# A change to a kernel

A Trainium2 kernel in Tile. Each change is traced through the code before it is run; then its result is given, and at the end why.

## The reference

~~~python
import numpy as np
import jax
import jax.numpy as jnp
def _softmax(x, axis=-1):
    return jax.nn.softmax(x, axis=axis)
def _gelu(x):
    return jax.nn.gelu(x, approximate=True)
def _silu(x):
    return jax.nn.silu(x)
def _sigmoid(x):
    return jax.nn.sigmoid(x)
def _layernorm(x, axis=-1, eps=1e-5):
    m = jnp.mean(x, axis=axis, keepdims=True)
    v = jnp.var(x, axis=axis, keepdims=True)
    return (x - m) / jnp.sqrt(v + eps)
def _scatter_add(tgt, idx, src, axis=0):
    return tgt.at[idx].add(src)
def _segment_sum(src, seg, n):
    return jax.ops.segment_sum(src, seg, n)
kernel_name = 'mk_adj_resnorm_d2_adj_256_4917a7'
def setup_inputs(seed: int = 0):
    np.random.seed(seed)
    _w = jnp.asarray
    def _rec_inputs():
        import jax
        import jax.numpy as jnp
        _gk = jax.random.key(seed)
        x = -0.0002928 + 1 * jax.random.normal(jax.random.fold_in(_gk, 1), (8, 2048, 256), jnp.float32)
        _a = jax.random.bernoulli(jax.random.fold_in(_gk, 2), 0.00390625, (2048, 2048))
        _a = jnp.logical_or(_a, jnp.swapaxes(_a, -1, -2))
        _a = jnp.logical_or(_a, jnp.eye(2048, dtype=bool))
        adj = _a.astype(jnp.int32)
        return x, adj
    x, adj = _rec_inputs()
    def _L0_gnn_setup():
        import jax, jax.numpy as jnp
        import numpy as np
        ALPHA = 0.2
        NEG_INF = -1000000000000.0
        key = jax.random.key(seed)
        k1, k2, k3, k4, k5 = jax.random.split(key, 5)
        B, N, C_in, C_out = (8, 2048, 256, 256)
        inp = jax.random.normal(k1, (B, N, C_in), dtype=jnp.float32)
        adj = jax.random.randint(k2, (N, N), 0, 2, dtype=jnp.int32)
        limit = 1.414 * np.sqrt(6.0 / (C_in + C_out))
        W1 = jax.random.uniform(k3, (C_in, C_out), jnp.float32, -limit, limit)
        W2 = jax.random.uniform(k4, (C_in, C_out), jnp.float32, -limit, limit)
        W3 = jax.random.uniform(k5, (C_in, C_out), jnp.float32, -limit, limit)
        return {'inp': inp, 'adj': adj, 'W1': W1, 'W2': W2, 'W3': W3}
    _L0_gnn_all = _L0_gnn_setup()
    _L0_gnn_in = {k: v for k, v in _L0_gnn_all.items() if k in ('W1', 'W2', 'W3', )}
    del _L0_gnn_all
    def _L1_gnn_setup():
        import jax, jax.numpy as jnp
        import numpy as np
        IN_DIM = 256
        OUT_DIM = 64
        NUM_HEADS = 4
        ALPHA = 0.2
        NEG_INF = -9000000000000000.0
        key = jax.random.key(seed)
        k1, k2, k3, k4 = jax.random.split(key, 4)
        B, N = (4, 2048)
        h = jax.random.normal(k1, (B, N, IN_DIM), dtype=jnp.float32)
        adj = jax.random.randint(k2, (N, N), 0, 2, dtype=jnp.int32)
        W = jax.random.normal(k3, (IN_DIM, NUM_HEADS * OUT_DIM), dtype=jnp.float32) * (1.0 / np.sqrt(IN_DIM))
        a = jax.random.normal(k4, (2 * OUT_DIM,), dtype=jnp.float32) * (1.0 / np.sqrt(2 * OUT_DIM))
        return {'h': h, 'adj': adj, 'W': W, 'a': a}
    _L1_gnn_all = _L1_gnn_setup()
    _L1_gnn_in = {k: v for k, v in _L1_gnn_all.items() if k in ('W', 'a', )}
    del _L1_gnn_all
    return {
        "x": x,
        "adj": adj,
        "L0_gnn_W1": _L0_gnn_in["W1"],
        "L0_gnn_W2": _L0_gnn_in["W2"],
        "L0_gnn_W3": _L0_gnn_in["W3"],
        "L1_gnn_W": _L1_gnn_in["W"],
        "L1_gnn_a": _L1_gnn_in["a"],
    }
def reference(x, adj, L0_gnn_W1, L0_gnn_W2, L0_gnn_W3, L1_gnn_W, L1_gnn_a):
    import jax
    import jax.numpy as jnp
    def _L0_gnn_ref(inp, adj, W1, W2, W3):
        import jax, jax.numpy as jnp
        import numpy as np
        ALPHA = 0.2
        NEG_INF = -1000000000000.0
        h1 = jnp.einsum('bnc,cd->bnd', inp, W1)
        h2 = jnp.einsum('bnc,cd->bnd', inp, W2)
        h3 = jnp.einsum('bnc,cd->bnd', inp, W3)
        e = jnp.einsum('bnd,bmd->bnm', h1, h2)
        e = jax.nn.leaky_relu(e, ALPHA)
        e = jnp.where(adj[None, :, :] > 0, e, NEG_INF)
        attention = jax.nn.softmax(e, axis=-1)
        h_prime = jnp.einsum('bnm,bmd->bnd', attention, h3)
        return jax.nn.relu(h_prime)
    def _L1_gnn_ref(h, adj, W, a):
        import jax, jax.numpy as jnp
        import numpy as np
        IN_DIM = 256
        OUT_DIM = 64
        NUM_HEADS = 4
        ALPHA = 0.2
        NEG_INF = -9000000000000000.0
        B, N, _ = h.shape
        H, D = (NUM_HEADS, OUT_DIM)
        q = (h @ W).reshape(B, N, H, D)
        a_src, a_dst = (a[:D], a[D:])
        e_src = jnp.einsum('bnhd,d->bnh', q, a_src)
        e_dst = jnp.einsum('bnhd,d->bnh', q, a_dst)
        e = e_src[:, :, None, :] + e_dst[:, None, :, :]
        e = jnp.where(e >= 0, e, ALPHA * e)
        mask = (adj > 0)[None, :, :, None]
        e = jnp.where(mask, e, NEG_INF)
        attn = jax.nn.softmax(e, axis=2)
        h_prime = jnp.einsum('bijh,bjhd->bihd', attn, q)
        return jax.nn.elu(h_prime.reshape(B, N, H * D))
    x = _layernorm(x + _L0_gnn_ref(x, adj, L0_gnn_W1, L0_gnn_W2, L0_gnn_W3), axis=-1)
    x = _layernorm(x + _L1_gnn_ref(x, adj, L1_gnn_W, L1_gnn_a), axis=-1)
    return x
_drawn_inputs = setup_inputs
def setup_inputs(seed=0):
    import zlib
    import numpy as np
    out = dict(_drawn_inputs(seed))
    spreads = {}
    factors = {}
    for name, (base, spread) in spreads.items():
        noise = np.random.default_rng([zlib.crc32(name.encode()), seed]).standard_normal(out[name].shape)
        drawn = base * np.exp(spread * noise) if base else spread * noise
        out[name] = jnp.asarray(drawn.astype(out[name].dtype))
    for name, factor in factors.items():
        out[name] = (out[name] * factor).astype(out[name].dtype)
    return out
~~~

## The kernel

This version passes the check below. Parts that the changes do not touch are left out, as marked.

~~~python
import math
from collections import deque
from contextlib import ExitStack
import concourse.bass as bass
import concourse.tile as tile
from concourse import mybir
from concourse.bass import ts
from concourse.masks import make_identity
from concourse._compat import with_exitstack
F32 = mybir.dt.float32
BF16 = mybir.dt.bfloat16
I32 = mybir.dt.int32
I16 = mybir.dt.int16
I8 = mybir.dt.int8
AF = mybir.ActivationFunctionType
ALU = mybir.AluOpType
AX = mybir.AxisListType
PSUM = bass.MemoryType.PSUM
AT = bass.IndirectOffsetOnAxis
P = 128
ALPHA = 0.2
EPS = 1e-5
H = 4
D = 64
MASKED = -127.0
DOWN = 2.0**-60
UP = 2.0**60
LOWEST = -3.0e38
SLOTS = (38, 24, 23, 21, 20, 19, 19, 18, 17, 17, 16, 15, 15, 14, 13, 12)
CHUNK = 2
RING = 16
LEAD = 5
LATE = 6
SHARE = 5
FAR = float(2**16)
class Weights:
    def __init__(self, nc, const, tmp, ps_tile, w1, w2, w3, wq, a, C, tag):
        KC = C // P
        self.ident = const.tile([P, P], F32, tag="ident", name=f"{tag}ident")
        make_identity(nc, self.ident)
        self.mhalf = const.tile([P, 1], F32, tag="mhalf", name=f"{tag}mhalf")
        nc.gpsimd.memset(self.mhalf, -0.5)
        self.roots = const.tile([P, 2], F32, tag="roots", name=f"{tag}roots")
        nc.gpsimd.memset(self.roots[:, 0:1], EPS)
        nc.gpsimd.memset(self.roots[:, 1:2], -math.log(2.0) / 3.0)
        self.w3 = const.tile([P, KC, C], F32, tag="w3", name=f"{tag}w3_sb")
        self.wqs = const.tile([P, KC, C + 2 * H], F32, tag="wqs", name=f"{tag}wqs")
        self.A = const.tile([P, KC, C], F32, tag="A", name=f"{tag}A")
        a_bc = const.tile([P, 2 * D], F32, tag="a_bc", name=f"{tag}a_bc")
        w12 = tmp.tile([P, 2, KC, C], F32, tag="t", name=f"{tag}w12")
        for t, src in ((w12[:, 0], w1), (w12[:, 1], w2), (self.w3, w3)):
            nc.scalar.dma_start(t, src.rearrange("(k p) d -> p k d", p=P))
        nc.scalar.dma_start(self.wqs[:, :, :C], wq.rearrange("(k p) d -> p k d", p=P))
        nc.scalar.dma_start(a_bc, a.rearrange("(o d) -> o d", o=1).to_broadcast([P, 2 * D]))
        self.given = w12, a_bc
        self.of = nc, tmp, ps_tile, C, tag
    def products(self):
        nc, tmp, ps_tile, C, tag = self.of
        w12, a_bc = self.given
        KC = C // P
        wT = tmp.tile([P, 2, KC, C], F32, tag="t", name=f"{tag}wT")
        for i in range(2):
            pt = ps_tile(f"{tag}ps_w{i}")
            ptv = pt[:, : KC * C].rearrange("p (k d) -> p k d", k=KC)
            for kd in range(KC):
                for kc in range(KC):
                    nc.tensor.transpose(
                        ptv[:, kd, ts(kc, P)], w12[:, i, kc, ts(kd, P)], self.ident
                    )
            nc.vector.tensor_copy(wT[:, i], ptv)
        pa = ps_tile(f"{tag}ps_A")
        for kc in range(KC):
            for kd in range(KC):
                nc.tensor.matmul(
                    pa[:, ts(kc, C)],
                    lhsT=wT[:, 0, kd, ts(kc, P)],
                    rhs=wT[:, 1, kd, :],
                    start=(kd == 0),
                    stop=(kd == KC - 1),
                )
        nc.vector.tensor_copy(self.A, pa[:, : KC * C].rearrange("p (k d) -> p k d", k=KC))
        for k in range(KC):
            for j in range(2):
                prod = tmp.tile([P, H, D], F32, tag="t", name=f"{tag}wa_{k}_{j}")
                nc.vector.tensor_tensor(
                    prod,
                    self.wqs[:, k, :C].rearrange("p (h d) -> p h d", h=H),
                    a_bc[:, ts(j, D)].unsqueeze(1).to_broadcast([P, H, D]),
                    ALU.mult,
                )
                nc.vector.tensor_reduce(
                    self.wqs[:, k, C + (1 - j) * H : C + (2 - j) * H], prod, AX.X, ALU.add
                )
    def rows_of(self, nc, const, j, C):
        self.wd = const.tile([P, C // P, P], F32, tag="wd", name="wd")
        nc.gpsimd.memset(self.wd, 0.0)
        for k in range(C // P):
            nc.vector.tensor_copy(
                self.wd[:, k, :].rearrange("p (h r) -> p h r", h=H)[:, :, 0],
                self.wqs[:, k, C + (1 - j) * H : C + (2 - j) * H],
            )
# ... lines 102 to 114 left out
):
    nc = tc.nc
    B, N, C = x.shape
    NT = N // P
    KC = C // P
    HB = B // 2
    HC = HB * C
    HG = HB * H
    HW = HC // 2
    CD = C + H
    QW = 2 * CD
    offs = [sum(SLOTS[:t]) for t in range(NT)]
    total = sum(SLOTS)
    const = ctx.enter_context(tc.tile_pool(name="const", bufs=1))
    ring = ctx.enter_context(tc.tile_pool(name="ring", bufs=RING))
    xop = ctx.enter_context(tc.tile_pool(name="xown", bufs=2))
    xrp = ctx.enter_context(tc.tile_pool(name="xres", bufs=3))
    gp = ctx.enter_context(tc.tile_pool(name="g", bufs=2))
    wp = ctx.enter_context(tc.tile_pool(name="wide", bufs=4))
    qp = ctx.enter_context(tc.tile_pool(name="q", bufs=1))
    hsp = ctx.enter_context(tc.tile_pool(name="hs", bufs=2))
    ep = ctx.enter_context(tc.tile_pool(name="e", bufs=3))
    sp = ctx.enter_context(tc.tile_pool(name="small", bufs=4))
    ps = ctx.enter_context(tc.tile_pool(name="ps", bufs=4, space=PSUM))
    psa = ctx.enter_context(tc.tile_pool(name="psa", bufs=4, space=PSUM))
    def ps_tile(name):
        return ps.tile([P, 512], F32, tag="ps", name=name)
    def acc_tile(name):
        return psa.tile([P, 512], F32, tag="acc", name=name)
    def ring_tile(name):
        return ring.tile([P, CHUNK * 2 * QW], F32, tag="ring", name=name)
    def wide_tile(name):
        return wp.tile([P, 2 * QW], F32, tag="t", name=name)
    def gather(dst, table, index):
        nc.gpsimd.indirect_dma_start(
            out=dst, out_offset=None, in_=table, in_offset=AT(ap=index, axis=0),
            bounds_check=table.shape[0] - 1, oob_is_err=False,
        )
    def scatter(group, table, index, src):
        nc.gpsimd.engine_nop()
        ins = nc.gpsimd.indirect_dma_start(
            out=table, out_offset=AT(ap=index, axis=0), in_=src, in_offset=None
        )
        tc.declare_no_dep(ins.ins, group=group, reason="no row is written twice")
        tc.add_to_no_dep_group(group, ins.ins)
    xg = [tc.dram_tile([N, HC], F32, name=f"xg_{h}") for h in range(2)]
    edges = tc.dram_tile([N, N], F32, name="edges")
    x1s = [tc.dram_tile([N, HC], F32, name=f"x1s_{h}") for h in range(2)]
# ... lines 163 to 171 left out
    for it in range(NT):
        r = ring_tile(f"adj_{it}")
        nc.sync.dma_start(r[:, :N].bitcast(I32), adj[ts(it, P), :])
        adjs.append(r)
    count = xrp.tile([P, N], I16, tag="xr", name="count")
    nc.gpsimd.iota(count, pattern=[[1, N]], base=1, channel_multiplier=0)
    ids = const.tile([P, NT], F32, tag="ids", name="ids")
# ... lines 179 to 181 left out
    meta = hsp.tile([P, NT, 8], F32, tag="hs", name="meta")
    nc.gpsimd.memset(meta, 0.0)
    cap = const.tile([P, NT], F32, tag="cap", name="cap")
# ... lines 185 to 187 left out
    ones = const.tile([P, P], F32, tag="ones", name="ones")
    nc.gpsimd.memset(ones, 1.0)
    deg = const.tile([P, NT], F32, tag="deg", name="deg")
    junk = hsp.tile([P, N], BF16, tag="hs", name="junk")
    def numbered(v):
        nc.vector.scalar_tensor_tensor(v, v.bitcast(I32), 0.0, count, ALU.is_gt, ALU.mult)
    for it in range(NT):
        v = adjs[it][:, :N]
        numbered(v)
        nc.scalar.activation(junk, v, AF.Sign, accum_out=deg[:, it : it + 1])
        nc.sync.dma_start(edges[ts(it, P), :], v)
        if it == 5:
            for b in range(HB):
                nc.sync.dma_start(xg[0][:, ts(b, C)], x[b])
    key = const.tile([P, NT], F32, tag="key", name="key")
    nc.vector.scalar_tensor_tensor(key, deg, float(N), ids, ALU.mult, ALU.subtract)
    nkey = const.tile([P, NT], F32, tag="nkey", name="nkey")
# ... lines 205 to 217 left out
    rank = const.tile([P, NT], F32, tag="rank", name="rank")
    ranki = const.tile([P, NT], I32, tag="ranki", name="ranki")
    sign = const.tile([P, NT // 2], F32, tag="sign", name="sign")
# ... lines 221 to 243 left out
    ranked = const.tile([P, 2, NT], F32, tag="ranked", name="ranked")
# ... lines 245 to 250 left out
    order = const.tile([P, NT], I32, tag="order", name="order")
    nc.vector.tensor_copy(order, ranked[:, 0, :])
    degs = ranked[:, 1, :]
    orderR = const.tile([P, NT, 2], I32, tag="orderR", name="orderR")
    orderP = const.tile([P, NT, 2], I32, tag="orderP", name="orderP")
    half = const.tile([P, NT, 2], F32, tag="half", name="half")
    oidx = const.tile([P, 2, 2, NT, 2], I32, tag="oidx", name="oidx")
    idx = const.tile([P, total], I32, tag="idx", name="idx")
    neg = const.tile([P, total], F32, tag="neg", name="neg")
    nc.vector.tensor_scalar(
        half.rearrange("p t r -> p (t r)"),
        ids[:, 0:1].to_broadcast([P, 2 * NT]), 63.5, None, ALU.is_gt,
    )
    for r in range(2):
# ... lines 265 to 275 left out
        nc.vector.tensor_copy(orderR[:, :, r], pr)
    nc.vector.scalar_tensor_tensor(orderP, orderR, 2.0, half, ALU.mult, ALU.add)
    setup.__exit__(None, None, None)
    ctx.enter_context(tc.manual_schedule(engines={mybir.EngineType.Pool}))
    def checks():
        worst = wide_tile("worst")[:, :P]
        nc.gpsimd.memset(worst, 0.0)
        bad = const.tile([P, 2 * NT], F32, tag="bad", name="bad")
        nc.vector.tensor_tensor(bad[:, :NT], degs, cap, ALU.is_gt)
        nc.vector.tensor_scalar(bad[:, NT:], degs, 0.5, None, ALU.is_lt)
        nc.vector.tensor_reduce(worst[:, 0:1], bad, AX.X, ALU.max)
        yield
        pb = ps_tile("ps_bad")
        nc.tensor.transpose(pb[:, :P], worst, ident)
        yield
        most = const.tile([P, 1], F32, tag="most", name="most")
        nc.vector.tensor_reduce(most[0:1, :], pb[0:1, :P], AX.X, ALU.max)
        nc.vector.tensor_copy(flag, most[0:1, :])
        yield
        nc.vector.scalar_tensor_tensor(half, half, 2.0 * N, orderR, ALU.mult, ALU.add)
        for h in range(2):
            for j in range(2):
                nc.vector.tensor_scalar(
                    oidx[:, h, j], half, float((h * HB + j) * N), None, ALU.add
                )
    up = list(range(NT))[::-1]
    def statistics(y, name):
        st = sp.tile([P, HB, nc.vector.BN_STATS_DIM], F32, tag="st", name=f"st_{name}", bufs=2)
        mv = sp.tile([P, HB, nc.vector.BN_AGGR_DIM], F32, tag="mv", name=f"mv_{name}")
        for b in range(HB):
            nc.vector.bn_stats(st[:, b, :], y[:, b, :])
            nc.vector.bn_aggr(mv[:, b, :], st[:, b, :])
            if b % 2 == 1:
                yield
        return mv
    def factors(mv, name):
        rstd = sp.tile([P, HB], F32, tag="rstd", name=f"rstd_{name}")
        z = sp.tile([P, HB], F32, tag="z", name=f"z_{name}", bufs=2)
        nc.scalar.activation(z, mv[:, :, 1], AF.Ln, bias=w.roots[:, 0:1])
        nc.scalar.activation(z, z, AF.Exp, bias=w.roots[:, 1:2], scale=-0.5)
        nc.vector.tensor_tensor(rstd, z, z, ALU.mult)
        nc.vector.scalar_tensor_tensor(rstd, mv[:, :, 1], EPS, rstd, ALU.add, ALU.mult)
        nc.vector.scalar_tensor_tensor(
            rstd, rstd, 3.0 * 2.0 ** (-2.0 / 3.0), z, ALU.subtract, ALU.mult, reverse0=True
        )
        nmr = sp.tile([P, HB], F32, tag="nmr", name=f"nmr_{name}")
        nc.vector.scalar_tensor_tensor(nmr, mv[:, :, 0], -1.0, rstd, ALU.mult, ALU.mult)
        return rstd, nmr
    def normalise(dst, y, b, rstd, nmr):
        nc.scalar.activation(
            dst[:, b, :], y[:, b, :], AF.Identity,
            bias=nmr[:, b : b + 1], scale=rstd[:, b : b + 1],
        )
    def transposed(src, name, dst):
        for i in range(2):
            pt = ps_tile(f"ps_t_{name}_{i}")
            for j in range(4):
                nc.tensor.transpose(pt[:, ts(j, P)], src[:, ts(4 * i + j, P)], ident)
            yield
            nc.scalar.copy(dst[:, ts(i, 512)], pt)
        yield
    def projected(srcT, weight, name, evict):
        for i in range(2):
            pp = ps_tile(f"ps_p_{name}_{i}")
            for j in range(2):
                for k in range(KC):
                    nc.tensor.matmul(
                        pp[:, ts(j, C)],
                        lhsT=srcT[:, ts((2 * i + j) * KC + k, P)],
                        rhs=weight[:, k, :],
                        start=(k == 0),
                        stop=(k == KC - 1),
                    )
            yield
            evict(i, pp)
        yield
    class Unit:
        def __init__(self, layer, h, t):
            self.layer, self.h, self.t = layer, h, t
            self.K = SLOTS[t]
            self.name = f"{layer}_{h}_{t}"
            n = self.K if self.K <= RING * CHUNK * 3 // 4 else -(-self.K // 2)
            self.parts = [(k, min(n, self.K - k)) for k in range(0, self.K, n)]
            self.chunks = [[] for _ in self.parts]
            self.p = [None] * len(self.parts)
            self.ps = [None] * len(self.parts)
            self.m, self.s = [], []
            self.ready = False
    scored, tabled = [0], [0]
    evictions = deque()
    late = deque()
    clock = [0]
    credits = [RING]
    jobs = deque()
    def chunk_job(u, i, c):
        k0, K = u.parts[i]
        n = min(CHUNK, K - c * CHUNK)
        r = ring_tile(f"s_{u.name}_{i}_{c}")
        table = (xg, qg)[u.layer][u.h]
        rows = r[:, : CHUNK * table.shape[1]].rearrange("p (s w) -> p s w", s=CHUNK)
        for s in range(n):
            o = offs[u.t] + k0 + c * CHUNK + s
            gather(rows[:, s, :], table[:, :], idx[:, o : o + 1])
        u.chunks[i].append((rows, n, clock[0]))
    def pump():
        while jobs and credits[0] > 0 and jobs[0][0]():
            credits[0] -= 1
            jobs.popleft()[1]()
    listed = [False] * NT
    loaded = {}
    def list_job(t):
        r = ring_tile(f"nb_{t}")[:, :N]
        if t in up[:3]:
            gather(r.bitcast(I32), adj, order[:, t : t + 1])
        else:
            gather(r, edges[:, :], order[:, t : t + 1])
        loaded[t] = r
    def neighbours(t):
        K, o = SLOTS[t], offs[t]
        while t not in loaded:
            yield
        v = loaded[t]
        if t in up[:3]:
            numbered(v)
        rounds = -(-K // 8)
        m = sp.tile([P, 40], F32, tag="m", name=f"m_{t}")
        for i in range(rounds):
            nc.vector.max(m[:, ts(i, 8)], v)
            yield
            if i + 1 < rounds:
                nc.vector.match_replace(v, m[:, ts(i, 8)], v, 0.0)
                yield
        credits[0] += 1
        nc.vector.tensor_scalar(neg[:, o : o + K], m[:, :K], 0.5, LOWEST, ALU.is_lt, ALU.mult)
        far = sp.tile([P, 40], F32, tag="far", name=f"far_{t}", bufs=2)[:, :K]
        nc.vector.tensor_scalar(far, m[:, :K], 0.5, FAR, ALU.is_lt, ALU.mult)
        nc.vector.scalar_tensor_tensor(
            idx[:, o : o + K], m[:, :K], 1.0, far, ALU.subtract, ALU.add
        )
        listed[t] = True
    def before0(u):
        xo = xop.tile([P, HC], F32, tag="xo", name=f"xo_{u.name}")
        gather(xo, xg[u.h][:, :], order[:, u.t : u.t + 1])
        u.xr = xrp.tile([P, 2, HW], F32, tag="xr", name=f"xr_{u.name}")
        for r in range(2):
            for c in range(2):
                nc.sync.dma_start(
                    u.xr[64 * c : 64 * c + 64, r, :], xo[64 * r : 64 * r + 64, ts(c, HW)]
                )
        for _ in range(4):
            yield
        xT = wide_tile(f"xT_{u.name}")
        yield from transposed(xo, f"x_{u.name}", xT)
        while scored[0] < u.index - 1:
            yield
        u.g = gp.tile([P, HC], F32, tag="g", name=f"g_{u.name}")
        yield from projected(
            xT, w.A, f"g_{u.name}", lambda i, pp: nc.scalar.copy(u.g[:, ts(i, 512)], pp)
        )
        u.ready = True
    def logits0(u):
        while not u.ready:
            yield 0
        for i, (k0, K) in enumerate(u.parts):
            n, o = f"{u.name}_{i}", offs[u.t] + k0
            e = ep.tile([P, HB, K], F32, tag="e", name=f"e_{n}")
            for k in range(K):
                c, s = divmod(k, CHUNK)
                while len(u.chunks[i]) <= c:
                    yield 0
# ... lines 446 to 448 left out
                for b in range(HB):
                    jt = sp.tile([P, C], BF16, tag="j", name=f"j_{n}_{k}_{b}", bufs=1)
# ... lines 451 to 467 left out
            m = sp.tile([P, HG], F32, tag="m1", name=f"m_{n}")[:, :HB]
# ... lines 469 to 472 left out
            sm = sp.tile([P, HG], F32, tag="s1", name=f"s_{n}")[:, :HB]
            nc.vector.tensor_reduce(sm, p, AX.X, ALU.add)
            if len(u.parts) == 1:
                nc.vector.reciprocal(sm, sm)
                nc.vector.tensor_tensor(p, p, sm.unsqueeze(2).to_broadcast(wide), ALU.mult)
            u.m.append(m)
            u.s.append(sm)
            u.p[i] = p
            yield 0
    def shares(u, G):
        f = sp.tile([P, 2, HG], F32, tag="f", name=f"f_{u.name}", bufs=1)[:, :, :G]
        top = sp.tile([P, HG], F32, tag="top", name=f"top_{u.name}", bufs=1)[:, :G]
# ... lines 485 to 493 left out
        fs = sp.tile([P, 2, 2, HG // 2], F32, tag="fs", name=f"fs_{u.name}", bufs=1)
        fs = fs[:, :, :, : G // 2]
        for r in range(2):
# ... lines 497 to 507 left out
            nc.vector.tensor_copy(fs[:, :, r, :], pf)
        return fs
    def add_slot(u, acc, k, K, rows, s):
        w_ = (C, CD)[u.layer]
        for c in range(2):
            for r in range(2):
# ... lines 514 to 524 left out
    def sums0(u):
        accs = []
        for i, (k0, K) in enumerate(u.parts):
# ... lines 528 to 530 left out
            for k in range(K):
                c, s = divmod(k, CHUNK)
                rows, n, _ = u.chunks[i][c]
                for b in range(HB):
# ... lines 535 to 541 left out
                yield 1
            accs.append(acc)
        def evict():
            u.hs = hsp.tile([P, HC], F32, tag="hs", name=f"hs_{u.name}")
            if len(accs) == 1:
                for r in range(2):
                    nc.scalar.copy(u.hs[:, ts(r, HW)], accs[0][r])
                return
            fs = shares(u, HB)
            for r in range(2):
                for j in range(2):
                    v = u.hs[:, ts(2 * r + j, C)]
                    nc.scalar.activation(
                        v, accs[0][r][:, ts(j, C)], AF.Copy, scale=fs[:, 0, r, j : j + 1]
                    )
                    nc.vector.scalar_tensor_tensor(
                        v, accs[1][r][:, ts(j, C)], fs[:, 1, r, j : j + 1], v, ALU.mult, ALU.add
                    )
        evictions.append(evict)
    def after0(u):
        h, t, n = u.h, u.t, u.name
        while evictions:
            evictions.popleft()()
        hs = u.hs
        hT = wide_tile(f"hT_{n}")
        yield from transposed(hs, f"h_{n}", hT)
        y = wide_tile(f"y0_{n}")[:, :HC]
        def residual(i, pp):
            nc.vector.scalar_tensor_tensor(
                y[:, ts(i, 512)], pp, 0.0, u.xr[:, i, :], ALU.max, ALU.add
            )
        yield from projected(hT, w.w3, f"h_{n}", residual)
        yb = y.rearrange("p (b c) -> p b c", b=HB)
        mv = yield from statistics(yb, n)
        yield
        yield
        rstd, nmr = factors(mv, n)
        yield
        for b in range(HB):
            normalise(yb, yb, b, rstd, nmr)
            if b % 2 == 1:
                yield
        nc.sync.dma_start(x1s[h][ts(t, P), :], y)
        x1T = wide_tile(f"x1T_{n}")
        yield from transposed(y, f"x1_{n}", x1T)
        qrow = qp.tile([P, 2, QW], F32, tag="q", name=f"q_{n}")
        so = sp.tile([P, 2, HG // 2], F32, tag="so", name=f"so_{n}", bufs=2)
        for i in range(HB):
            r, j = divmod(i, 2)
            pq = ps_tile(f"ps_q_{n}_{i}")
            for k in range(KC):
                nc.tensor.matmul(
                    pq[:, : C + 2 * H],
                    lhsT=x1T[:, ts(i * KC + k, P)],
                    rhs=w.wqs[:, k, :],
                    start=(k == 0),
                    stop=(k == KC - 1),
                )
            yield
            nc.scalar.copy(qrow[:, r, ts(j, CD)], pq[:, :CD])
            nc.vector.tensor_copy(so[:, r, ts(j, H)], pq[:, CD : CD + H])
        for c in range(2):
            nc.sync.dma_start(
                own_d[h][ts(t, P), ts(c, HG // 2)].rearrange("(r p) g -> p r g", r=2),
                so[64 * c : 64 * c + 64],
            )
        def store():
            for r in range(2):
                scatter(
                    f"q{h}",
                    qg[h].rearrange("n (q c) -> (n q) c", q=2),
                    orderP[:, t, r : r + 1],
                    qrow[:, r, :],
                )
            tabled[0] += 1
        late.append((clock[0] + 8, store))
    def before1(u):
        h, t = u.h, u.t
        u.own = sp.tile([P, HG], F32, tag="own", name=f"own_{u.name}")
        nc.sync.dma_start(u.own, own_d[h][ts(t, P), :])
        u.ready = True
        yield
    def logits1(u):
        while not u.ready:
            yield 0
        for i, (k0, K) in enumerate(u.parts):
            n, o = f"{u.name}_{i}", offs[u.t] + k0
            wide = [P, K, HG]
            so = u.own.rearrange("p (b g) -> p b g", b=HB)
            e = ep.tile(wide, F32, tag="e", name=f"e_{n}")
            for c in range(-(-K // CHUNK)):
                while len(u.chunks[i]) <= c:
                    yield 0
                while clock[0] < u.chunks[i][c][2] + 5:
                    yield 0
                rows, ns, _ = u.chunks[i][c]
                nc.vector.tensor_tensor(
                    e[:, c * CHUNK : c * CHUNK + ns, :].rearrange("p s (b g) -> p s b g", b=HB),
                    rows[:, :ns, :].rearrange("p s (b w) -> p s b w", b=HB)[:, :, :, C:],
                    so.unsqueeze(1).to_broadcast([P, ns, HB, H]),
                    ALU.add,
                )
                yield ns
            p = e
            nc.vector.scalar_tensor_tensor(p, e, ALPHA, e, ALU.mult, ALU.max)
            nc.vector.tensor_tensor(
                p, p, neg[:, o : o + K].unsqueeze(2).to_broadcast(wide), ALU.add
            )
            yield 0
            m = sp.tile([P, HG], F32, tag="m1", name=f"m1_{n}")
            nc.vector.tensor_reduce(m, p.rearrange("p k c -> p c k"), AX.X, ALU.max)
            nc.vector.tensor_tensor(p, p, m.unsqueeze(1).to_broadcast(wide), ALU.subtract)
            nc.scalar.activation(p, p, AF.Exp)
            yield 0
            yield 0
            pw = ps_tile(f"p_{n}")[:, : K * HG].rearrange("p (k c) -> p k c", k=K)
            sm = sp.tile([P, HG], F32, tag="s1", name=f"s1_{n}")
            nc.vector.tensor_reduce(sm, p.rearrange("p k c -> p c k"), AX.X, ALU.add)
            if len(u.parts) == 1:
                nc.vector.reciprocal(sm, sm)
                nc.vector.tensor_tensor(pw, p, sm.unsqueeze(1).to_broadcast(wide), ALU.mult)
                for k in range((SHARE - 1) * CHUNK, K, SHARE * CHUNK):
                    own = p[:, k : min(k + CHUNK, K), :]
                    some = [P, own.shape[1], HG]
                    nc.vector.tensor_tensor(own, own, sm.unsqueeze(1).to_broadcast(some), ALU.mult)
            else:
                nc.vector.tensor_copy(pw, p)
            u.m.append(m)
            u.s.append(sm)
            u.p[i], u.ps[i] = pw, p
            yield 0
    def sums1(u):
        u.xr = xrp.tile([P, 2, HW], F32, tag="xr", name=f"xr_{u.name}")
        nc.sync.dma_start(u.xr.rearrange("p r c -> p (r c)"), x1s[u.h][ts(u.t, P), :])
        while evictions:
            evictions.popleft()()
        u.accs = []
        for i, (k0, K) in enumerate(u.parts):
# ... lines 680 to 700 left out
            for c in range(chunks):
                if c % SHARE == 0 and c + SHARE - 1 < chunks:
                    weighted(c + SHARE - 1)
                if c % SHARE != SHARE - 1:
                    weighted(c)
                rows, n, _ = u.chunks[i][c]
                for s in range(n):
                    add_slot(u, acc, c * CHUNK + s, K, rows, s)
                    if s == n - 1:
                        credits[0] += 1
                    yield 1
            u.accs.append(acc)
    def after1(u):
        h, t, n = u.h, u.t, u.name
        v = u.accs[0]
        if len(u.accs) == 2:
            fs = shares(u, HG)
            v = wide_tile(f"v_{n}")[:, :HC]
            v = [v[:, ts(r, HW)] for r in range(2)]
            v2 = wide_tile(f"v2_{n}")[:, :HC]
            for r in range(2):
                for i, d in ((0, v[r]), (1, v2[:, ts(r, HW)])):
                    nc.vector.tensor_tensor(
                        d.rearrange("p (a d) -> p a d", d=D),
                        u.accs[i][r].rearrange("p (a d) -> p a d", d=D),
                        fs[:, i, r, :].unsqueeze(2).to_broadcast([P, HG // 2, D]),
                        ALU.mult,
                    )
                nc.vector.tensor_tensor(v[r], v[r], v2[:, ts(r, HW)], ALU.add)
            yield
        ex = wide_tile(f"ex_{n}")[:, :HC]
        for r in range(2):
            nc.scalar.activation(ex[:, ts(r, HW)], v[r], AF.Exp)
        nc.scalar.activation(ex, ex, AF.Relu, bias=ones[:, 0:1], scale=-1.0)
        yield
        yield
        y = u.xr.rearrange("p r c -> p (r c)")
        nc.vector.tensor_tensor(y, y, ex, ALU.subtract)
        yield
        for r in range(2):
            nc.vector.scalar_tensor_tensor(
                u.xr[:, r, :], v[r], 0.0, u.xr[:, r, :], ALU.max, ALU.add
            )
        yield
        yb = y.rearrange("p (b c) -> p b c", b=HB)
        mv = yield from statistics(yb, n)
        def store(o):
            for r in range(2):
                for j in range(2):
                    scatter(
                        "out",
                        out.rearrange("b n c -> (b n) c"),
                        oidx[:, h, j, t, r : r + 1],
                        o[:, 2 * r + j, :],
                    )
        rstd, nmr = factors(mv, n)
        o = wide_tile(f"o_{n}")[:, :HC].rearrange("p (b c) -> p b c", b=HB)
        yield
        for b in range(HB):
            normalise(o, yb, b, rstd, nmr)
            if b % 2 == 1:
                yield
        late.append((clock[0] + LATE, lambda: store(o)))
    units = [Unit(0, h, t) for h in range(2) for t in up]
    mixed = up[:8] + up[15:] + up[8:15]
    units += [Unit(1, 0, t) for t in mixed] + [Unit(1, 1, t) for t in mixed[::-1]]
    for j, u in enumerate(units):
        if j == 0:
            for t in up[:3]:
                jobs.append((lambda: True, lambda t=t: list_job(t)))
        elif j + 2 < NT:
            t = up[j + 2]
            jobs.append((lambda: True, lambda t=t: list_job(t)))
        for i, (k0, K) in enumerate(u.parts):
            for c in range(-(-K // CHUNK)):
                jobs.append(
                    (
                        lambda u=u: listed[u.t] and (u.layer == 0 or tabled[0] >= NT * (u.h + 1)),
                        lambda u=u, i=i, c=c: chunk_job(u, i, c),
                    )
                )
    for j, u in enumerate(units):
        u.index = j
    before = (before0, before1)
    logits = (logits0, logits1)
    sums = (sums0, sums1)
    after = (after0, after1)
    ahead = [0.0]
    def all_logits():
        for u in units:
            yield from logits[u.layer](u)
            scored[0] += 1
    def finish(u):
        yield from after[u.layer](u)
    stream = all_logits()
    queues = [deque() for _ in range(3)]
    starts, ends, lists = queues
    def tick(limit):
        pump()
        while late and late[0][0] <= clock[0]:
            late.popleft()[1]()
        for _ in range(2):
            if ahead[0] < limit:
                ahead[0] += next(stream, 0)
        for queue in queues:
            for _ in range(min(len(queue), 2)):
                if queue and next(queue[0], queue) is queue:
                    queue.popleft()
        clock[0] += 1
    for t in up[:3]:
        lists.append(neighbours(t))
    for u in units[:3]:
        starts.append(before[u.layer](u))
    ends.append(checks())
    for j, u in enumerate(units):
        begun = False
        if 0 < j and j + 2 < NT:
            lists.append(neighbours(up[j + 2]))
        while len(ends) > 1:
            tick(0)
        if 2 <= j < 10:
            b, half = divmod(j - 2, 2)
            n = ts(half, N // 2)
            nc.sync.dma_start(xg[1][n, ts(b, C)], x[HB + b, n])
        left = float(u.K)
        for share in sums[u.layer](u):
            ahead[0] -= share
            left -= share
            tick(left + units[min(j + 1, len(units) - 1)].K + LEAD)
            if not begun and left <= u.K / 2 and j + 3 < len(units):
                begun = True
                v = units[j + 3]
                starts.append(before[v.layer](v))
        ends.append(finish(u))
    while any(queues) or late:
        tick(0)
@with_exitstack
def general_path(
    ctx: ExitStack,
    tc: tile.TileContext,
    x: bass.AP,
    adj: bass.AP,
    w1: bass.AP,
    w2: bass.AP,
    w3: bass.AP,
    wq: bass.AP,
    a: bass.AP,
    out: bass.AP,
):
    nc = tc.nc
    B, N, C = x.shape
    NT = N // P
    KC = C // P
    NCH = N // 512
    const = ctx.enter_context(tc.tile_pool(name="gconst", bufs=1))
    maskp = ctx.enter_context(tc.tile_pool(name="gmask", bufs=1))
    xp = ctx.enter_context(tc.tile_pool(name="gxrow", bufs=NT))
    widep = ctx.enter_context(tc.tile_pool(name="gwide", bufs=2 * H))
    valp = ctx.enter_context(tc.tile_pool(name="gval", bufs=1))
    tp = ctx.enter_context(tc.tile_pool(name="gt", bufs=4))
    ptp = ctx.enter_context(tc.tile_pool(name="gpT", bufs=2))
    ep = ctx.enter_context(tc.tile_pool(name="gepi", bufs=2))
    sp = ctx.enter_context(tc.tile_pool(name="gsmall", bufs=8))
    ps = ctx.enter_context(tc.tile_pool(name="gps", bufs=3, space=PSUM))
    psa = ctx.enter_context(tc.tile_pool(name="gpsa", bufs=2, space=PSUM))
    def ps_tile(name):
        return ps.tile([P, 1024], F32, tag="ps", name=name)
    def wide_tile(name):
        return widep.tile([P, N], F32, tag="wide", name=name)
    w = Weights(nc, const, tp, ps_tile, w1, w2, w3, wq, a, C, "g")
    w.products()
    w.rows_of(nc, const, 1, C)
    ident = w.ident
    mask = maskp.tile([P, NT, N], I8, tag="mask", name="gmask")
    for it in range(NT):
        t = tp.tile([P, N], I32, tag="t", name=f"gadj_{it}")
        nc.scalar.dma_start(t, adj[ts(it, P), :])
        nc.vector.tensor_scalar(mask[:, it, :], t, 0.0, MASKED, ALU.is_le, ALU.mult)
    def batch(b):
        xrows = []
        for it in range(NT):
            t = xp.tile([P, C], F32, tag="x", name=f"gx_{it}")
            nc.sync.dma_start(t, x[b, ts(it, P), :])
            xrows.append(t)
        def transpose_rows(dst, name):
            for g in range(NT // 4):
                pt = ps_tile(f"gps_x_{name}_{g}").rearrange("p (k n) -> p k n", k=KC)
                for j in range(4):
                    for k in range(KC):
                        nc.tensor.transpose(
                            pt[:, k, ts(j, P)], xrows[4 * g + j][:, ts(k, P)], ident
                        )
                nc.vector.tensor_copy(dst[0][:, ts(g, 512)], pt[:, 0, :])
                nc.scalar.copy(dst[1][:, ts(g, 512)], pt[:, 1, :])
        def transpose_p(t, name):
            pT = ptp.tile([P, NT, P], F32, tag="pT", name=f"gpT_{name}")
            for half in range(2):
                pt = ps_tile(f"gps_t_{name}_{half}").rearrange("p (j n) -> p j n", n=P)
                for j in range(8):
                    nc.tensor.transpose(pt[:, j, :], t[:, ts(half * 8 + j, P)], ident)
                nc.scalar.copy(pT[:, ts(half, 8), :], pt)
            return pT
        def masked_max(t, it, name):
            mx = sp.tile([P, 1], F32, tag="mx", name=f"gmx_{name}")
# ... lines 905 to 914 left out
            nm = sp.tile([P, 1], F32, tag="nm", name=f"gnm_{name}")
            nc.vector.tensor_scalar_mul(nm, mx, -1.0)
            return nm
        def layernorm(y, dst, name):
            st = sp.tile([P, nc.vector.BN_STATS_DIM], F32, tag="st", name=f"gst_{name}")
            nc.vector.bn_stats(st, y)
            mv = sp.tile([P, nc.vector.BN_AGGR_DIM], F32, tag="mv", name=f"gmv_{name}")
            nc.vector.bn_aggr(mv, st)
            rstd = sp.tile([P, 1], F32, tag="rstd", name=f"grstd_{name}")
            nc.gpsimd.tensor_scalar_add(rstd, mv[:, 1:2], EPS)
            nc.gpsimd.tensor_tensor(rstd, rstd, w.mhalf, ALU.pow)
            nc.vector.tensor_scalar(dst, y, mv[:, 0:1], rstd, ALU.subtract, ALU.mult)
# ... lines 927 to 942 left out
        h3 = valp.tile([P, NT, C], F32, tag="val", name="gh3")
# ... lines 944 to 955 left out
        for it in range(NT):
            t = tp.tile([P, N], F32, tag="t", name=f"gt0_{it}")
            for half in range(2):
                pe = ps_tile(f"gps_e_{it}_{half}")
                for j in range(2):
                    for k in range(KC):
                        nc.tensor.matmul(
                            pe[:, ts(j, 512)],
                            lhsT=gT[k][:, ts(it, P)],
                            rhs=xT[k][:, ts(2 * half + j, 512)],
                            start=(k == 0),
                            stop=(k == KC - 1),
                        )
                nc.scalar.mul(t[:, ts(half, 1024)], pe, DOWN)
            nc.vector.scalar_tensor_tensor(t, t, ALPHA, t, ALU.mult, ALU.max)
            nm = masked_max(t, it, f"0_{it}")
            sm = sp.tile([P, 1], F32, tag="sm0", name=f"gsm0_{it}")
            nc.scalar.activation(t, t, AF.Exp, bias=nm, accum_out=sm)
            pT = transpose_p(t, f"0_{it}")
            acc = psa.tile([P, 512], F32, tag="acc", name=f"gacc0_{it}")[:, :C]
# ... lines 976 to 979 left out
            rs = sp.tile([P, 1], F32, tag="rs0", name=f"grs0_{it}")
            nc.vector.reciprocal(rs, sm)
            u = ep.tile([P, C], F32, tag="u", name=f"gu0_{it}")
            nc.scalar.activation(u, acc, AF.Relu, scale=rs)
            y = ep.tile([P, C], F32, tag="y", name=f"gy0_{it}")
# ... lines 985 to 988 left out
        dT = tp.tile([P, N], F32, tag="t", name="gdT")
# ... lines 990 to 1001 left out
        q = valp.tile([P, NT, C], F32, tag="val", name="gq")
        s = sp.tile([P, NT, H], F32, tag="s", name="gs", bufs=1)
# ... lines 1004 to 1019 left out
        for h in range(H):
            d1.append(wide_tile(f"gd1_{h}"))
            nc.gpsimd.partition_broadcast(d1[h], dT[32 * h : 32 * h + 1, :])
            d2.append(wide_tile(f"gd2_{h}"))
            nc.vector.tensor_scalar_mul(d2[h], d1[h], ALPHA)
        for it in range(NT):
            sm = sp.tile([P, H], F32, tag="sm1", name=f"gsm1_{it}")
            acc = psa.tile([P, 512], F32, tag="acc", name=f"gacc1_{it}")[:, :C]
            for h in range(H):
                t = tp.tile([P, N], F32, tag="t", name=f"gt1_{it}_{h}")
# ... lines 1030 to 1043 left out
            rs = sp.tile([P, H], F32, tag="rs1", name=f"grs1_{it}")
            nc.vector.reciprocal(rs, sm)
            u = ep.tile([P, C], F32, tag="u", name=f"gu1_{it}")
# ... lines 1047 to 1052 left out
            n = ep.tile([P, C], F32, tag="n", name=f"gn_{it}")
            nc.vector.tensor_scalar_min(n, u, 0.0)
            nc.scalar.activation(n, n, AF.Exp)
            y = ep.tile([P, C], F32, tag="y", name=f"gy1_{it}")
            nc.vector.scalar_tensor_tensor(y, n, -1.0, xrows[it], ALU.add, ALU.add)
            nc.vector.scalar_tensor_tensor(y, u, 0.0, y, ALU.max, ALU.add)
            layernorm(y, xrows[it], f"1_{it}")
            nc.sync.dma_start(out[b, ts(it, P), :], xrows[it])
    with tc.For_i(0, B, 1) as b:
        batch(b)
# ... lines 1063 to 1074 left out
):
    nc = tc.nc
    flagp = ctx.enter_context(tc.tile_pool(name="flag", bufs=1))
    flag = flagp.tile([1, 1], I32, tag="flag", name="flag")
# ... lines 1079 to 1084 left out
_INS = ["x", "adj", "L0_gnn_W1", "L0_gnn_W2", "L0_gnn_W3", "L1_gnn_W", "L1_gnn_a"]
def kernel(**inputs):
# ... lines 1087 to 1093 left out
    for name in _INS:
        v = _np.ascontiguousarray(inputs[name])
        arrays[f"in_{name}_dram"] = v
        args.append(
            nc.dram_tensor(
# ... lines 1099 to 1102 left out
    args.append(nc.dram_tensor("out_0_dram", shape, F32, kind="ExternalOutput").ap())
    with _tile.TileContext(nc) as tc:
        kernel_body(tc, *args)
    r = _run(nc, [arrays], core_ids=[0])
    return r.results[0]["out_0_dram"]
~~~

## The check

Each version is built for the chip and then run in the instruction-level simulator with its race detector on. The run must end, and the outputs must be finite and agree with the reference within bounds. A version can fail by a data race, a semaphore race, a deadlock, NaN or inf, wrong values, a read of memory that it has not written, or a refusal by the build. The simulator fills memory that was never written with NaN and refuses most reads of bytes that still belong to an earlier tile. Tile gives a tile its slot at its first write; tiles of one tag take their slots in the order in which the code first writes them, while other ready work may be reordered; a deadlock over slots is found when the kernel is built.

## Change 1, to the kernel above

~~~diff
--- before.py
+++ after.py
@@ -31,6 +31,7 @@
 RING = 16
 LEAD = 5
 LATE = 6
+LEADERS = 6
 SHARE = 5
 FAR = float(2**16)
 class Weights:
@@ -361,7 +362,7 @@
             self.ps = [None] * len(self.parts)
             self.m, self.s = [], []
             self.ready = False
-    scored, tabled = [0], [0]
+    scored, tabled = [0], [0, 0]
     evictions = deque()
     late = deque()
     clock = [0]
@@ -613,7 +614,7 @@
                     orderP[:, t, r : r + 1],
                     qrow[:, r, :],
                 )
-            tabled[0] += 1
+            tabled[h] += 1
         late.append((clock[0] + 8, store))
     def before1(u):
         h, t = u.h, u.t
@@ -761,21 +762,26 @@
             if b % 2 == 1:
                 yield
         late.append((clock[0] + LATE, lambda: store(o)))
-    units = [Unit(0, h, t) for h in range(2) for t in up]
+    units = [Unit(0, 0, t) for t in up[:LEADERS]]
+    for t, v in zip(up, up[LEADERS:]):
+        units += [Unit(0, 1, t), Unit(0, 0, v)]
+    units += [Unit(0, 1, t) for t in up[NT - LEADERS :]]
     mixed = up[:8] + up[15:] + up[8:15]
     units += [Unit(1, 0, t) for t in mixed] + [Unit(1, 1, t) for t in mixed[::-1]]
+    def listing(j):
+        return 0 < j < 2 * NT - 2 and units[j + 2].h == 0
     for j, u in enumerate(units):
         if j == 0:
             for t in up[:3]:
                 jobs.append((lambda: True, lambda t=t: list_job(t)))
-        elif j + 2 < NT:
-            t = up[j + 2]
+        elif listing(j):
+            t = units[j + 2].t
             jobs.append((lambda: True, lambda t=t: list_job(t)))
         for i, (k0, K) in enumerate(u.parts):
             for c in range(-(-K // CHUNK)):
                 jobs.append(
                     (
-                        lambda u=u: listed[u.t] and (u.layer == 0 or tabled[0] >= NT * (u.h + 1)),
+                        lambda u=u: listed[u.t] and (u.layer == 0 or tabled[u.h] >= NT),
                         lambda u=u, i=i, c=c: chunk_job(u, i, c),
                     )
                 )
@@ -814,14 +820,13 @@
     ends.append(checks())
     for j, u in enumerate(units):
         begun = False
-        if 0 < j and j + 2 < NT:
-            lists.append(neighbours(up[j + 2]))
+        if listing(j):
+            lists.append(neighbours(units[j + 2].t))
         while len(ends) > 1:
             tick(0)
-        if 2 <= j < 10:
-            b, half = divmod(j - 2, 2)
-            n = ts(half, N // 2)
-            nc.sync.dma_start(xg[1][n, ts(b, C)], x[HB + b, n])
+        if j < HB:
+            for n in (ts(0, N // 2), ts(1, N // 2)):
+                nc.sync.dma_start(xg[1][n, ts(j, C)], x[HB + j, n])
         left = float(u.K)
         for share in sums[u.layer](u):
             ahead[0] -= share
~~~

### Trace

1. The diff, in order.
 - `LEADERS = 6`: a Python constant.
 - `tabled` becomes `[0, 0]`, and `store` in `after0` does `tabled[h] += 1`. This is a trace-time counter that gates gathers of `qg`.
 - The layer 0 `units` are reordered so the halves interleave. This changes the order of first writes for tags ring, xo, xr, g, e, hs, q and acc.
 - `listing(j)` replaces `j + 2 < NT`, both for list jobs and for `neighbours`.
 - The chunk gate reads `tabled[u.h] >= NT`.
 - The `xg[1]` fill moves from j = 2..9 (half a batch each) to j = 0..3 (a whole batch in two DMAs each).

2. The unit list by hand. `up` is 15..0, with K = 12, 13, 14, 15, 15, 16, 17, 17, 18, 19, 19, 20, 21, 23, 24, 38. Indices 0..5 are (h0, up0..up5). `zip(up, up[6:])` gives ten pairs, so index 6 is (h1, up0), 7 is (h0, up6), 8 is (h1, up1), and so on to 24 (h1, up9) and 25 (h0, up15). `up[10:]` gives 26..31. That is 32 layer 0 units, each (h, t) once, and layer 1 still begins at 32.

3. Is every list built once and before its use? `listing` is true at j = 1, 2, 3 (units 3, 4, 5), false at 4 (unit 6 is h1), true at 5, 7, ..., 23 (units 7, 9, ..., 25). With the three initial lists this makes 3 + 3 + 10 = 16. `units[j + 2]` is at most index 31. A job and its `neighbours` use the same predicate, so each list credit taken is returned by `credits[0] += 1`. An h1 unit uses a t already listed by an h0 unit earlier in the FIFO of jobs. This closes.

4. Can anything read `xg[1]` before its fill is written in the code? Tile derives dependencies in the order of the code, so a gather traced first would read unwritten DRAM. The first h1 unit is 6, and two reads belong to it.
 - `before0(units[6])` is appended at j = 3 inside the loop over `sums`, after the `if j < HB` block of j = 3. All eight DMAs are therefore already traced.
 - `chunk_job` for unit 6 is riskier: `listed[up0]` is true from early on and `pump` runs in every tick, including `while len(ends) > 1: tick(0)` at j = 3, which stands before the last two fill DMAs.

5. The credits decide that second case. The FIFO runs: three lists, c0 (6 chunks), list up3, c1 (7), list up4, c2 (7), list up5, c3 (8), c4 (8), c5 (8), list up6 at position j = 5 ahead of c5, then c6. At j = 3, before sums of unit 3, everything of units 0..2 may have been returned. Unit 3 holds ceil(15/2) = 8 and unit 4 holds 8: together 16 = `RING`. Nothing after c4 can be pumped until unit 3's sums free slots, even with `listed[up5]` already true. The layer 0 release line falls in the omitted part of `sums0`, but rows are read there through `u.chunks[i][c]`, so it cannot sensibly precede the sums. Those ticks come after the fill of j = 3, and c5 plus a list still stand ahead of c6. The reads therefore follow the writes, and Tile places the waits.

6. Are the fill's shapes right? For j = 0..3 the destination is `xg[1][n, ts(j, C)]`, [1024, 256]; the source `x[HB + j, n]` has batch 4..7 and the same shape. Both halves of n are covered, so all 2048 rows and 1024 columns are written. These are DRAM to DRAM copies on sync, with no wait on a slot. The old block rebound `half`, which `checks` closes over; the new one does not.

7. The layer 1 gate. `qg[0]` needs 16 stores; the last comes from unit 25, whose `finish` is queued after its sums and whose store fires 8 ticks after. `tabled[0] >= 16` then holds around j = 27, before unit 32's sums. `qg[1]` needs the store of unit 31, traced while unit 32 runs; its first reader is unit 48. The old count `NT * (h + 1)` would have been wrong with interleaved halves, and the per-half count matches what is read. Groups `q0` and `q1` still lift ordering only among scatters of their own half.

8. `qrow` has one slot, with its reads delayed by `clock[0] + 8`. Could the next `after0` write `qrow` before that store is traced? A new `after0` passes 17 yields before its first copy (3 + 3 + 2 + 2 + 1 + 2 + 3 + 1). At two steps per tick, at most 15 steps run before the store's tick. The old tile's read is traced first, whatever the unit order.

9. Do the e tiles (three slots) overfill at the split unit? K = 38 exceeds 24, so unit 25 has two parts of 19, ten chunks each, now between units 24 and 26 (ten each). A fourth live e tile would need chunks of part 1 and of units 26 and 27 while part 0 still holds some: more than 16 credits. The same limit holds at 23..25 (12 + 10 + 10) and for 6, 7, 8 (6 + 9 + 7 = 22). No gather is traced that waits for a release traced after it, which matters because Pool keeps its written order.

10. Could the head of the job FIFO block for ever? Unit 23 (K = 24) needs 12 chunks plus at most one list tile, 13 of 16. For unit 25, part 1 proceeds as part 0's sums release. The list for unit 25 is taken before c23 and drained by `neighbours` at j = 23. Layer 0 gathers do not depend on `tabled`. The loop always advances.

11. The xo and xr slots. `before0` is started three units ahead as earlier, and `while len(ends) > 1` still ensures unit j-2 is finished before sums of j, so xr of j+1 has its slot. `u.index` is set after the reorder, so `scored[0] < u.index - 1` stays consistent.

12. Layer 1 row reads. `before1(units[32])` at j = 29 reads `own_d[0]` rows of up0, written after unit 0. Unit 40 (up15) reads rows from unit 25. h1 rows are read from j = 45 on, all written by about 33. Ring columns past 2048 and padded rows depend on omitted lines; the total of ring tiles is unchanged.

13. Weighing it: no fault was found. The riskiest new access is unit 6's gather of `xg[1]`; `while jobs and credits[0] > 0` with units 3 and 4 holding all 16 credits keeps it after the fill. Values do not depend on the order of units. The omitted parts of `sums0` and `logits0` leave a little doubt. The forecast is a pass.

Verdict before the run: it passes the check (chance of passing: 88 in 100).

### Result

The version passed the check.

## Why change 1 passed

A near version produced NaN or inf:

~~~text
NonfiniteError: xg_1_98 has 32768 nan elements, 25% of the runs that the gather moves
~~~

From that version to this one:

~~~diff
--- before.py
+++ after.py
@@ -825,8 +825,7 @@
         while len(ends) > 1:
             tick(0)
-        if 1 <= j <= HB:
-            for half in range(2):
-                n = ts(half, N // 2)
-                nc.sync.dma_start(xg[1][n, ts(j - 1, C)], x[HB + j - 1, n])
+        if j < HB:
+            for n in (ts(0, N // 2), ts(1, N // 2)):
+                nc.sync.dma_start(xg[1][n, ts(j, C)], x[HB + j, n])
         left = float(u.K)
         for share in sums[u.layer](u):
~~~

The reorder puts unit 6 at `Unit(0, 1, t)` with t = `up[0]`, so the first read of `xg[1]` comes far earlier than before. That first read is the `gather(xo, xg[u.h][:, :], ...)` at the head of `before0(units[6])`. It is appended during the sums of j = 3, by `v = units[j + 3]`, and steps in a following tick. The change fills one batch per trip under `if j < HB:`, ahead of `for share in sums`, so all eight DMAs are written by then. Tile tracks dependences in the order of the code, so the gather then waits for the fill.

The near version filled batch `j - 1` at j = 1..4, so the last batch was written at j = 4, after that gather. One batch of four is missing: 128 rows of 256 columns, or 32768 of 131072 elements, the 25% in the message. The message does not name the reader; the `xo` gather is likely. A chunk gather of unit 6 fits less well: before the fill at j = 4, `c4` (8 credits) and the list of `up[6]` (1) leave 7 for `c5`, which needs 8, so `c6` cannot start.

The deciding rule, a read must stand after its writer in the code, comes from the code, the dependence tracking of Tile and the message.

On a chip. No chip run of this version is shown, and a pass in the simulator leaves that open.

The trace in hindsight. The forecast was right. Step 4's first bullet decided it: `before0(units[6])` is appended at j = 3, after that trip's fill. False there is "`chunk_job` for unit 6 is riskier", repeated in step 13 as kept by the credits: in the near version the credits would still hold `c6` back, while the `xo` gather, the likely reader, is not held by them and can overtake the fill. The unit list, list count, 17 yields, 15 steps and chunk counts recount correctly. Step 7's "traced while unit 32 runs" is too early by the printed counts: a lone generator in `ends` takes one step per tick, and unit 32 has 12 slots against the 21 steps of `after0` and the 8 ticks before `store`, so unless omitted lines of `sums1` stall, that store falls in unit 33, still well before unit 48. Steps 5 and 10 lean on the credit release left out of `sums0`, and step 12 leaves ring columns to omitted lines; the pass settles these doubts for the simulator only.

To carry over. When a change reorders work units and a table is filled inside the same loop, find the first prefetch that reads the table, here started three units ahead, and check that the last fill is written before it.
